# A change to a kernel

A Trainium2 kernel in raw Bass. Each change is traced through the code before it is run; then its result is given, and at the end why.

## The inputs

From the reference program:

~~~python
kernel_name = 'mk_lm_tower_d1_tok_ids1024_r4_8efcdd'
~~~

The reference program's inputs, by name, type and shape:

~~~text
x: int32 [1, 2048]
L0_tok_weight: float32 [32000, 256]
L0_attn_wq: float32 [256, 256]
L0_attn_wk: float32 [256, 256]
L0_attn_wv: float32 [256, 256]
L0_attn_out_w: float32 [256, 256]
L0_attn_out_b: float32 [256]
L0_ffn_Wr: float32 [256, 8]
L0_ffn_br: float32 [8]
L0_ffn_W_up: float32 [4, 256, 682]
L0_ffn_b_up: float32 [4, 682]
L0_ffn_W_down: float32 [8, 682, 256]
L0_ffn_b_down: float32 [8, 256]
~~~

## The kernel

This version passes the check below. Parts that the changes do not touch are left out, as marked.

~~~python
import concourse.bass as bass
from concourse import mybir
from contextlib import ExitStack
P = 128
S, D, H, DH = 2048, 256, 16, 16
VOCAB = 32000
E, F, GS = 8, 682, 2
NT = S // P
NC, CW = 4, 512
TC = NT // NC
K2 = D // P
EPS = 1e-5
PER_EXPERT = S // E
FT = -(-F // P)
FL = F - (FT - 1) * P
TW = 2000
TABLE_COLS = VOCAB * D // P
NCHUNK = TABLE_COLS // TW
RING = 8
AUX = 14
ALIBI = 12
KROWS = AUX + 6 * DH
Q_PART = [0, 0, 0, 1, 1, 2]
K_PART = [0, 1, 2, 0, 1, 0]
GH = 4
PAIRS = H // GH // 2
UNITS = 2 * sum(4 * c + 4 for c in range(NC))
STEPS = UNITS // 2
DIAGS = 2 * 4 * NC
SR, PR = 3, 5
SAFE = 30.0
ROUND_UP = 1.02
RING_CREDIT = RING
PV_CREDIT, EXP_CREDIT = 3, 3
LAG = 2
LEVELS = [28, 24, 20, 16, 12, 8, 4, 0]
def tower_kernel(nc, x, tok_weight, wq, wk, wv, out_w, out_b, Wr, br, W_up, b_up, W_down, b_down,
# ... lines 38 to 41 left out
    ALU = mybir.AluOpType
    ACT = mybir.ActivationFunctionType
    X = mybir.AxisListType.X
    ctx = ExitStack()
    with ctx:
        def sb(name, shape, dt):
            return ctx.enter_context(nc.sbuf_tensor(name, shape, dt))
        def sem(name):
            return ctx.enter_context(nc.semaphore(name))
        region_a = sb("region_a", [P, 16384], fp32)
        region_b = sb("region_b", [P, 12288], fp32)
        probs = sb("probs", [P, PR, 2 * CW], fp32)
        v_all = sb("v_all", [P, NT, H, DH + 1], fp32)
        v_grp = sb("v_grp", [P, 2, NT, GH, DH + 1], fp32)
        attn = sb("attn", [P, NT, D], fp32)
# ... lines 57 to 59 left out
        keep_sb = sb("keep_sb", [P, P], fp32)
# ... lines 61 to 65 left out
        o_sb = sb("o_sb", [P, CW], fp32)
# ... lines 67 to 101 left out
        rinv = small[:, 208:224]
# ... lines 103 to 116 left out
        ps = ctx.enter_context(nc.psum_tensor("ps", [P, 8, 512], fp32))
# ... lines 118 to 154 left out
        slow_in = sem("slow_in")
        slow_pos = sem("slow_pos")
        slow_scores = sem("slow_scores")
        slow_read = sem("slow_read")
        slow_trans = sem("slow_trans")
        slow_step = sem("slow_step")
        slow_shift = sem("slow_shift")
        opnd_in = [sem(f"opnd_in{b}") for b in range(2)]
        recip_step = sem("recip_step")
        pos_copied = sem("pos_copied")
        vg_ready = sem("vg_ready")
        score_done = sem("score_done")
        exp_done = sem("exp_done")
        masked = sem("masked")
        pv_done = sem("pv_done")
        o_copied = sem("o_copied")
        o_trans = sem("o_trans")
        o_normed = sem("o_normed")
# ... lines 173 to 244 left out
        eq_sum = sel[:, 1617:1618]
        sel_sum = sel[:, 1618:1619]
        zero_row = sel[:, 1620:1748]
        resid = sel[:, 1748:1876].rearrange("p (e t) -> p e t", e=E)
        token_sb = sel[:, 1880:1896].bitcast(bf16)
        y_sb = v_grp[:, :, :, :, :].rearrange("p a b c d -> p (a b c d)")[:, 0:1024].rearrange(
            "p (b m d) -> p b m d", b=2, m=2)
        lists = v_grp[:, :, :, :, :].rearrange("p a b c d -> p (a b c d)")[:, 1024:1200]
        list_f = lists[:, 0:80].rearrange("p (n v) -> p n v", n=2 * E)
        list_id = lists[:, 80:96].bitcast(u32)
        list_idf = lists[:, 96:112]
        list_g = lists[:, 112:128]
        block = ctx.enter_context(nc.Block())
        @block.sync
        def _(sp):
            with nc.allow_non_contiguous_dma(reason="a token per partition"):
                sp.dma_start(ids[:, :], x.rearrange("a (t p) -> p (a t)", p=P).bitcast(u32)).then_inc(load_ids, 16)
            sp.dma_start(ident[:, :], identity).then_inc(load_const, 16)
            sp.dma_start(keep_sb[:, :], keep).then_inc(load_const, 16)
            sp.dma_start(head_sb[:, :, :], head_rows).then_inc(load_const, 16)
            sp.dma_start(out_b_row, out_b.rearrange("(a n) -> a n", a=1)).then_inc(load_const, 16)
            sp.dma_start(wr_sb[:, :, :], Wr.rearrange("(k p) e -> p k e", p=P)).then_inc(load_const, 16)
            sp.dma_start(br_row, br.rearrange("(a n) -> a n", a=1)).then_inc(load_const, 16)
            for w, src in enumerate((wq, wk, wv, out_w)):
                sp.dma_start(w_raw[:, w, :, :], src.rearrange("(k p) n -> p k n", p=P)).then_inc(load_w, 16)
            table = tok_weight.rearrange("(p r) d -> p (r d)", p=P)
            with sp.Fori(0, NCHUNK // RING) as it:
                for s in range(RING):
                    sp.wait_ge(table_used, it * RING + s + 1 + RING_CREDIT - RING)
                    sp.dma_start(ring[:, s, :], table[:, bass.ds((it * RING + s) * TW, TW)]).then_inc(table_in[s], 16)
            sp.wait_ge(table_used, NCHUNK + RING_CREDIT)
            sp.dma_start(cos_sb, cos_t).then_inc(rope_in, 16)
# ... lines 277 to 282 left out
            with sp.If(sp.value_load(flag[0:1, 0:1]) != 0):
                sp.dma_start(key_sb, key_pos).then_inc(slow_pos, 16)
                sp.dma_start(q_pos, query_pos).then_inc(slow_pos, 16)
                with sp.Fori(0, PAIRS) as it:
                    for h in range(2 * GH):
                        sp.wait_ge(slow_scores, it * (2 * GH * NT) + h * NT)
                        head = it * (2 * GH) + h
                        sp.dma_start(slow_k[0:AUX, :], aux_k[bass.ds(head, 1), :, :].rearrange("a r n -> (a r) n")).then_inc(slow_in, 16)
                        sp.dma_start(slow_q[0:ALIBI, :], aux_q[bass.ds(head, 1), :, :].rearrange("a r n -> (a r) n")).then_inc(slow_in, 16)
                        sp.dma_start(slow_q[ALIBI:AUX, :], shift_lo[0:2, :]).then_inc(slow_in, 16)
                        for r in range(6):
                            at = AUX + r * DH
                            sp.dma_start(slow_k[at:at + DH, :], parts[h * DH:(h + 1) * DH, 1, K_PART[r], bass.ds(it, 1), :].rearrange("p a n -> p (a n)")).then_inc(slow_in, 16)
                            sp.dma_start(slow_q[at:at + DH, :], parts[h * DH:(h + 1) * DH, 0, Q_PART[r], bass.ds(it, 1), :].rearrange("p a n -> p (a n)")).then_inc(slow_in, 16)
                sp.wait_ge(slow_shift, 1)
                for a in range(2):
# ... lines 299 to 302 left out
            with sp.Fori(0, PAIRS) as it:
                for b in range(2):
                    sp.wait_ge(score_done, it * ((b + 1) * UNITS))
                    for j in range(GH):
                        head = it * (2 * GH) + (b * GH + j)
                        sp.dma_start(opnd[0:AUX, b, 0, j, :], aux_k[bass.ds(head, 1), :, :].rearrange("a r n -> (a r) n")).then_inc(opnd_in[b], 16)
                        sp.dma_start(opnd[0:ALIBI, b, 1, j, :], aux_q[bass.ds(head, 1), :, :].rearrange("a r n -> (a r) n")).then_inc(opnd_in[b], 16)
                        sp.dma_start(opnd[ALIBI:AUX, b, 1, j, :], shifts[:, bass.ds(head, 1), :].rearrange("r a n -> r (a n)")).then_inc(opnd_in[b], 16)
                        p0 = b * GH * DH + j * DH
                        for r in range(6):
                            at = AUX + r * DH
                            sp.dma_start(opnd[at:at + DH, b, 0, j, :], parts[p0:p0 + DH, 1, K_PART[r], bass.ds(it, 1), :].rearrange("p a n -> p (a n)")).then_inc(opnd_in[b], 16)
                            sp.dma_start(opnd[at:at + DH, b, 1, j, :], parts[p0:p0 + DH, 0, Q_PART[r], bass.ds(it, 1), :].rearrange("p a n -> p (a n)")).then_inc(opnd_in[b], 16)
            sp.wait_ge(score_done, (2 * PAIRS - 1) * UNITS)
            for g in range(E // GS):
                sp.dma_start(w_up_sb[:, g, :, :], W_up[g].rearrange("(k p) f -> p k f", p=P)).then_inc(w_up_in, 16)
                with nc.allow_non_contiguous_dma(reason="a bias per partition"):
                    sp.dma_start(b_up_sb[:, g, 0:FT - 1], b_up[g, 0:(FT - 1) * P].rearrange("(t p) -> p t", p=P)).then_inc(w_up_in, 16)
                    sp.dma_start(b_up_sb[0:FL, g, FT - 1:FT], b_up[g, (FT - 1) * P:F].rearrange("(p a) -> p a", a=1)).then_inc(w_up_in, 16)
            sp.wait_ge(opnd_in[0], 16 * 15 * GH * PAIRS)
            sp.wait_ge(opnd_in[1], 16 * 15 * GH * PAIRS)
            for e in range(E):
                sp.dma_start(w_down_sb[:, e, 0:FT - 1, :], W_down[e, 0:(FT - 1) * P, :].rearrange("(t p) d -> p t d", p=P)).then_inc(w_down_in, 16)
# ... lines 326 to 335 left out
            for t in range(NT):
                sp.wait_ge(x2_ready, t + 1)
                sp.dma_start(out_v[:, t, :], attn[:, t, :]).then_inc(h2_out, 16)
                sp.dma_start(x2_v[:, t, :], x2_sb[:, t, :]).then_inc(x2_out, 16)
            sp.wait_ge(h2_out, 16 * NT)
        def scatter(pool, e):
            if e == 0:
                pool.wait_ge(h2_out, 16 * NT)
            else:
                pool.wait_ge(y_out[(e - 1) % 2], 32 * ((e - 1) // 2 + 1))
            for m in range(2):
                pool.wait_ge(y_ready, 2 * e + m + 1)
                pool.indirect_dma_start(out.rearrange("a s d -> (a s) d"), bass.IndirectOffsetOnAxis(ap=list_id[:, 2 * e + m:2 * e + m + 1], axis=0), y_sb[:, e % 2, m, :], None, compute_op=ALU.add).then_inc(y_out[e % 2], 16)
        @block.gpsimd
        def _(pool):
            pool.memset(eps_col, EPS).then_inc(ones_set, 1)
            pool.memset(ones_col, 1.0).then_inc(ones_set, 1)
            pool.memset(ones_row, 1.0).then_inc(ones_set, 1)
            pool.memset(o_sb[:, 0:P], 1.0).then_inc(ones_set, 1)
            pool.wait_ge(load_ids, 16)
            for t in range(NT):
                pool.indirect_dma_start(attn[:, t, :], None, tok_weight, bass.IndirectOffsetOnAxis(ap=ids[:, t:t + 1], axis=0)).then_inc(rows_in, 16)
            pool.wait_ge(w_trans, 4)
            pool.memset(v_all[:, :, :, DH:DH + 1], 1.0).then_inc(v_ones, 1)
            for n in range(2 * NC):
                pool.wait_ge(roped_mul, 2 * n + 2)
                if n >= 2:
                    pool.wait_ge(part_dve, 2 * (n - 2) + 2)
                    pool.wait_ge(squared, n - 1)
                r = rope_f[:, 2 + n % 2, :, :]
                pool.tensor_tensor(out=r[:, 0, :], in0=rope_a[:, 0, :], in1=rope_a[:, 1, :], op=ALU.subtract).then_inc(roped, 1)
                pool.tensor_tensor(out=r[:, 1, :], in0=rope_b[:, 0, :], in1=rope_b[:, 1, :], op=ALU.add).then_inc(roped, 1)
            with pool.Fori(0, PAIRS) as it:
                for b in range(2):
                    if b == 0:
                        pool.wait_ge(v_copied, 2 * NC)
                    pool.wait_ge(pv_done, it * ((b + 1) * STEPS) + PV_CREDIT)
                    pool.tensor_copy(v_grp[:, b, :, :, :], v_all[:, :, bass.ds(it * (2 * GH) + b * GH, GH), :]).then_inc(vg_ready, 1)
            for e in range(E):
                pool.wait_ge(list_ready, e + 1)
                if e == 0:
                    pool.wait_ge(x2_out, 16 * NT)
                if e >= 2:
                    pool.wait_ge(tok_trans, e - 1)
                for m in range(2):
                    pool.indirect_dma_start(tok_rows[:, e % 2, m, :], None, x2_rows, bass.IndirectOffsetOnAxis(ap=list_id[:, 2 * e + m:2 * e + m + 1], axis=0)).then_inc(tok_in[e % 2], 16)
                if e >= 1:
                    scatter(pool, e - 1)
            scatter(pool, E - 1)
            for b in range(2):
                pool.wait_ge(y_out[b], 32 * (E // 2))
        @block.scalar
        def _(act):
            act.wait_ge(w_trans, 4)
            for w in range(4):
                act.activation(w_t[:, w, :, :], ps[:, w, :].rearrange("p (k n) -> p k n", k=K2), ACT.Copy, scale=0.25 if w == 0 else 1.0).then_inc(w_copied, 1)
            with act.Fori(0, NCHUNK // RING) as it:
                for s in range(RING):
                    act.wait_ge(table_in[s], it * 16 + 16)
                    act.activation(ring[:, s, :], ring[:, s, :], ACT.Abs, accum_out=abs_sum[:, bass.ds(it * RING + s, 1)]).then_inc(table_used, 1)
            act.wait_ge(ones_set, 4)
            act.wait_ge(var_ready, 1)
            act.activation(rstd, mv[:, :, 1], ACT.Sqrt, scale=c2, bias=eps_col).then_inc(std_ready, 1)
            act.wait_ge(xn_ready, 1)
            for n in range(NC):
                act.wait_ge(x_trans, n + 1)
                for k in range(K2):
# ... lines 403 to 406 left out
                for a in range(2):
                    t = n * TC + 2 * a
                    act.activation(v_all[:, t:t + 2, :, 0:DH], ps[:, 6 + a, :].rearrange("p (t h d) -> p t h d", t=2, h=H), ACT.Copy).then_inc(v_copied, 1)
                for o in range(2):
                    m = 2 * n + o
                    r = rope_f[:, 2 + m % 2, :, :]
                    e = rope_f[:, m % 2, :, :]
                    sl = slice(n * CW, (n + 1) * CW)
                    act.wait_ge(roped, 2 * m + 2)
                    act.activation(parts[:, o, 0, :, sl], r, ACT.Copy).then_inc(part_act, 1)
                    if m >= 1:
                        act.wait_ge(norm_done, m)
                    act.activation(squares, r, ACT.Square).then_inc(squared, 1)
                    act.wait_ge(part_dve, 2 * m + 1)
                    act.activation(parts[:, o, 1, :, sl], e, ACT.Copy).then_inc(part_act, 1)
            act.wait_ge(bound_in, 1)
            act.activation(norm2, norm2, ACT.Sqrt, scale=kmax[0:H, :]).then_inc(bound_ready, 1)
            with act.Fori(0, PAIRS) as it:
                for b in range(2):
                    u = 0
                    for c in range(NC):
                        for kt in range(4 * c + 4):
                            lo = max(0, kt - 4 * c) * P
                            for _ in range(2):
                                n = b * UNITS + u
                                act.wait_ge(score_done, it * (2 * UNITS) + n + 1)
                                act.wait_ge(pv_done, it * (2 * STEPS) + (n - PR) // 2 + 1 + PV_CREDIT)
                                act.activation(probs[:, n % PR, :].rearrange("p (j n) -> p j n", j=2)[:, :, lo:CW],
                                               ps[:, 2 * (u % SR):2 * (u % SR) + 2, lo:CW], ACT.Exp).then_inc(exp_done, 1)
                                u += 1
            for t in range(NT):
                act.wait_ge(at_trans, t + 1)
                if t >= 1:
                    act.wait_ge(y_done, t)
                act.activation(a_t[:, :, :], ps[:, 0, 0:256].rearrange("p (k n) -> p k n", k=K2), ACT.Copy).then_inc(at_copied, 1)
                act.wait_ge(var2_ready, t + 1)
                act.activation(rstd[:, t:t + 1], mv[:, t, 1:2], ACT.Sqrt, bias=eps_col).then_inc(std2_ready, 1)
                act.wait_ge(x2_trans, t + 1)
# ... lines 445 to 452 left out
            for e in range(E):
                for t in range(FT):
                    n = FL if t == FT - 1 else P
                    act.wait_ge(up_done, e * FT + t + 1)
                    if t == 0 and e >= 2:
                        act.wait_ge(down_done, 2 * (e - 1))
                    if e == 0 and t == 0:
                        act.wait_ge(mid_ones, 1)
                    act.activation(mid[0:n, e % 2, t, :], ps[0:n, 2 + t % 2, 0:256], ACT.Silu, bias=b_up_sb[0:n, e // GS, t:t + 1]).then_inc(mid_ready, 1)
        def expert_tok(dve, e):
            dve.wait_ge(tok_trans, e + 1)
            if e >= 2:
                dve.wait_ge(up_done, (e - 1) * FT)
            dve.tensor_copy(tok_t[:, e % 2, :, :], ps[:, 0, :].rearrange("p (k n) -> p k n", k=K2)).then_inc(tok_copied, 1)
        @block.vector
        def _(dve):
            steps = [0]
            def link(ins):
                steps[0] += 1
                ins.then_inc(dve_step, 1)
                dve.wait_ge(dve_step, steps[0])
            dve.memset(credits[:, 0:1], 0.0).then_inc(table_used, RING_CREDIT)
            dve.memset(credits[:, 1:2], 0.0).then_inc(pv_done, PV_CREDIT)
            dve.memset(credits[:, 2:3], 0.0).then_inc(exp_done, EXP_CREDIT)
            dve.wait_ge(table_used, NCHUNK + RING_CREDIT)
            dve.tensor_reduce(out=total, in_=abs_sum, op=ALU.add, axis=X).then_inc(sums_done, 1)
# ... lines 479 to 503 left out
            for n in range(NC):
                sl = slice(n * CW, (n + 1) * CW)
                for o in range(2):
# ... lines 507 to 511 left out
                    for buf, c_of, s_of in ((rope_a, q1, q2), (rope_b, q2, q1)):
                        dve.tensor_tensor(out=buf[:, 0, :], in0=c_of, in1=cos_sb[:, sl], op=ALU.mult)
                        dve.tensor_tensor(out=buf[:, 1, :], in0=s_of, in1=sin_sb[:, sl], op=ALU.mult).then_inc(roped_mul, 1)
                    r = rope_f[:, 2 + m % 2, :, :]
                    e = rope_f[:, m % 2, :, :]
# ... lines 517 to 521 left out
                    dve.wait_ge(norm_done, m + 1)
                    dst = norm2 if o == 0 else norm2k
                    dve.tensor_copy(dst[:, sl], ps[0:H, o, :]).then_inc(norm_copied, 1)
            dve.wait_ge(norm_copied, 2 * NC)
            link(dve.tensor_reduce(out=kmax[0:H, :], in_=norm2k, op=ALU.max, axis=X))
            dve.tensor_scalar(kmax[0:H, :], kmax[0:H, :], ROUND_UP * ROUND_UP, None, ALU.mult).then_inc(bound_in, 1)
            dve.wait_ge(bound_ready, 1)
            link(dve.tensor_scalar(shift_hi, norm2, -1.0, None, ALU.mult))
            dve.memset(shift_lo, 0.0).then_inc(shift_ready, 1)
            link(dve.tensor_reduce(out=within[0:H, :], in_=norm2, op=ALU.max, axis=X))
            dve.tensor_scalar(within[0:H, :], within[0:H, :], SAFE, None, ALU.is_le).then_inc(within_ready, 1)
            dve.wait_ge(within_sum, 1)
            dve.tensor_scalar(flag[:, :], ps[0:1, 7, 0:1], -1.0, float(H), ALU.mult, ALU.add).then_inc(flag_ready, 1)
            dve.wait_ge(flag_ready, 1)
            with dve.If(dve.value_load(flag[0:1, 0:1]) != 0):
                dve.wait_ge(slow_pos, 32)
                with dve.Fori(0, PAIRS) as it:
                    for h in range(2 * GH):
                        with dve.Fori(0, NT) as t:
                            n = it * (2 * GH * NT) + (t + h * NT)
                            dve.wait_ge(slow_scores, n + 1)
                            dve.wait_ge(slow_read, n * 4)
                            dve.tensor_scalar(slow_s, key_sb, q_pos, -1e30, ALU.is_gt, ALU.mult).then_inc(slow_read, 1)
                            dve.wait_ge(slow_read, n * 4 + 1)
                            dve.tensor_tensor(out=slow_s, in0=slow_s, in1=ps[:, 0:4, :].rearrange("p a n -> p (a n)"), op=ALU.add).then_inc(slow_read, 1)
                            dve.wait_ge(slow_read, n * 4 + 2)
                            dve.tensor_reduce(out=true_max[:, bass.ds(n, 1)], in_=slow_s, op=ALU.max, axis=X).then_inc(slow_read, 1)
                            dve.wait_ge(slow_read, n * 4 + 3)
                            dve.tensor_scalar(q_pos, q_pos, float(P), None, ALU.add).then_inc(slow_read, 1)
                        dve.wait_ge(slow_read, it * (2 * GH * NT * 4) + (h + 1) * NT * 4)
                        dve.tensor_scalar(q_pos, q_pos, -float(S), None, ALU.add).then_inc(slow_step, 1)
                        dve.wait_ge(slow_step, it * (2 * GH) + h + 1)
                dve.wait_ge(slow_trans, 1)
                mt = ps[:, 0, 0:2 * P].rearrange("p (a n) -> p a n", a=2)
                dve.tensor_scalar(max_rows, mt, -1.0, None, ALU.mult).then_inc(slow_step, 1)
                dve.wait_ge(slow_step, H + 1)
                dve.tensor_copy(max_hi, max_rows).then_inc(slow_step, 1)
                dve.wait_ge(slow_step, H + 2)
                dve.tensor_tensor(out=max_lo, in0=max_rows, in1=max_hi, op=ALU.subtract).then_inc(slow_shift, 1)
            with dve.Fori(0, PAIRS) as it:
                for b in range(2):
                    u = d = 0
                    for c in range(NC):
                        def finish(cc, bb, itv):
                            k = bb * NC + cc
                            dve.wait_ge(o_trans, itv * (2 * NC) + k + 1)
                            tr = ps[:, 7, :].rearrange("p (t j d) -> p t j d", t=4, j=GH)
                            dve.reciprocal(rinv.rearrange("p (t j) -> p t j", t=4), tr[:, :, :, DH]).then_inc(recip_step, 1)
                            dve.wait_ge(recip_step, itv * (2 * NC) + k + 1)
                            dst = attn[:, 4 * cc:4 * cc + 4, bass.ds(itv * (2 * GH * DH) + bb * GH * DH, GH * DH)].rearrange("p t (j d) -> p t j d", j=GH)
                            dve.tensor_tensor(out=dst, in0=tr[:, :, :, 0:DH], in1=rinv.rearrange("p (t j a) -> p t j a", t=4, a=1).to_broadcast([P, 4, GH, DH]), op=ALU.mult).then_inc(o_normed, 1)
                        for kt in range(4 * c + 4):
                            for _ in range(2):
                                n = b * UNITS + u
                                if kt >= 4 * c:
                                    lo = (kt - 4 * c) * P
                                    dve.wait_ge(exp_done, it * (2 * UNITS) + n + 1 + EXP_CREDIT)
                                    pv = probs[:, n % PR, :].rearrange("p (j n) -> p j n", j=2)[:, :, lo:lo + P]
                                    dve.tensor_tensor(out=pv, in0=pv, in1=keep_sb[:, :].rearrange("p (a n) -> p a n", a=1).to_broadcast([P, 2, P]), op=ALU.min).then_inc(masked, 1)
                                u += 1
                        k = b * NC + c
                        dve.wait_ge(pv_done, it * (2 * STEPS) + b * STEPS + u // 2 + PV_CREDIT)
                        dve.wait_ge(o_trans, it * (2 * NC) + k)
                        dve.tensor_copy(o_sb[:, :], ps[:, 6, :]).then_inc(o_copied, 1)
                        finish(c, b, it)
            for t in range(NT):
                dve.wait_ge(y_done, t + 1)
                dve.wait_ge(at_copied, t + 1)
                link(dve.scalar_tensor_tensor(out=attn[:, t, :], in0=tern[:, t, :], scalar=cval, in1=ps[:, 1, 0:256], op0=ALU.mult, op1=ALU.add))
                steps[0] += 1
                dve.bn_stats(out=stats[:, t, :], in_=attn[:, t, :]).then_inc(dve_step, 1)
                dve.wait_ge(dve_step, steps[0])
                dve.bn_aggr(out=mv[:, t, :], in_=stats[:, t, :]).then_inc(var2_ready, 1)
                dve.wait_ge(std2_ready, t + 1)
                link(dve.reciprocal(rinv[:, t:t + 1], rstd[:, t:t + 1]))
                link(dve.scalar_tensor_tensor(out=nbias[:, t:t + 1], in0=mv[:, t, 0:1], scalar=-1.0, in1=rinv[:, t:t + 1], op0=ALU.mult, op1=ALU.mult))
                dve.tensor_scalar(x2_sb[:, t, :], attn[:, t, :], rinv[:, t:t + 1], nbias[:, t:t + 1], ALU.mult, ALU.add).then_inc(x2_ready, 1)
                dve.wait_ge(logit_done, t + 1)
                dve.tensor_copy(logits[:, t, :], ps[:, 3, 0:E]).then_inc(logit_copied, 1)
            dve.wait_ge(logit_copied, NT)
            link(dve.tensor_reduce(out=lmax, in_=logits, op=ALU.max, axis=X))
            wide = lambda a: a.rearrange("p (t a) -> p t a", a=1).to_broadcast([P, NT, E])
            dve.tensor_tensor(out=logits, in0=logits, in1=wide(lmax), op=ALU.subtract).then_inc(logit_copied, 1)
            dve.wait_ge(expd, 1)
            link(dve.tensor_reduce(out=lsum, in_=logits, op=ALU.add, axis=X))
            link(dve.reciprocal(lsum, lsum))
            dve.tensor_tensor(out=soft.rearrange("p e t -> p t e"), in0=logits, in1=wide(lsum), op=ALU.mult).then_inc(soft_ready, 1)
            dve.wait_ge(soft_ready, 1)
            dve.tensor_copy(soft_rep.rearrange("p t (e s) -> p t e s", e=E), soft.rearrange("p e (t a) -> p t e a", a=1).to_broadcast([P, NT, E, P // E])).then_inc(soft_ready, 1)
            dve.wait_ge(sel_const, 16 * 5)
            link(dve.tensor_copy(values[:, :, :, 0:2], token_sb.rearrange("p (t a v) -> p t a v", t=NT, a=1).to_broadcast([P, NT, E, 2])))
            vv = values.rearrange("p t e v -> p e t v")
            link(dve.tensor_copy(vv[:, :, :, 2], soft))
# ... lines 615 to 647 left out
            dve.wait_ge(pos_copied, 1)
            def expert_out(e):
                for m in range(2):
                    dve.wait_ge(down_done, 2 * e + m + 1)
                    if e >= 2 and m == 0:
                        dve.wait_ge(y_out[e % 2], 32 * (e // 2))
                    dve.tensor_scalar(y_sb[:, e % 2, m, :], ps[:, 4 + m, 0:256], list_g[:, 2 * e + m:2 * e + m + 1], None, ALU.mult).then_inc(y_ready, 1)
            for e in range(E):
                for t in range(NT):
# ... lines 657 to 677 left out
        def _(pe):
# ... lines 679 to 686 left out
            pe.wait_ge(ones_set, 4)
            pe.matmul(ps[:, 7, 0:1], o_sb[:, 0:P], total, start=True, stop=True).then_inc(total_done, 1)
            pe.wait_ge(xn_ready, 1)
            pe.wait_ge(w_copied, 4)
            def norms(n):
                for o in range(2):
                    pe.wait_ge(squared, 2 * n + o + 1)
                    for k in range(K2):
                        last = pe.matmul(ps[0:H, o, :], head_sb[:, k, :], squares[:, k, :], start=(k == 0), stop=(k == K2 - 1))
                    last.then_inc(norm_done, 1)
            for n in range(NC):
                sl = slice(n * CW, (n + 1) * CW)
                if n >= 1:
# ... lines 700 to 715 left out
                    for k in range(K2):
                        last = pe.matmul(ps[:, 6 + t // 2, (t % 2) * D:(t % 2 + 1) * D], x_t[:, k, (n * TC + t) * P:(n * TC + t + 1) * P], w_t[:, 2, k, :], start=(k == 0), stop=(k == K2 - 1))
                last.then_inc(v_done, 1)
                norms(n)
            pe.wait_ge(norm_copied, 2 * NC)
            pe.wait_ge(v_copied, 2 * NC)
            pe.wait_ge(within_ready, 1)
            pe.matmul(ps[0:1, 7, 0:1], within[0:H, :], ones_col[0:H, :], start=True, stop=True).then_inc(within_sum, 1)
            pe.wait_ge(flag_ready, 1)
            with pe.If(pe.value_load(flag[0:1, 0:1]) != 0):
                with pe.Fori(0, PAIRS) as it:
                    for h in range(2 * GH):
                        pe.wait_ge(slow_in, it * (16 * 15 * 2 * GH) + 16 * 15 * (h + 1))
                        with pe.Fori(0, NT) as t:
                            pe.wait_ge(slow_read, it * (2 * GH * NT * 4) + (t * 4 + h * NT * 4))
                            for a in range(4):
                                last = pe.matmul(ps[:, a, :], slow_q[:, bass.ds(t * P, P)], slow_k[:, a * CW:(a + 1) * CW], start=True, stop=True)
                            last.then_inc(slow_scores, 1)
                pe.wait_ge(slow_read, H * NT * 4)
                for a in range(2):
                    last = pe.transpose(ps[:, 0, a * P:(a + 1) * P], true_max[:, a * P:(a + 1) * P], ident[:, :])
                last.then_inc(slow_trans, 1)
            with pe.Fori(0, PAIRS) as it:
                todo = []
                for b in range(2):
                    u = 0
                    for c in range(NC):
                        for kt in range(4 * c + 4):
                            todo.append((b, c, kt, u))
                            u += 2
                diag_count = [0]
                def scores(b, c, kt, u):
                    lo = max(0, kt - 4 * c) * P
                    if u == 0:
                        pe.wait_ge(opnd_in[b], it * (16 * 15 * GH) + 16 * 15 * GH)
                    for a in range(2):
                        n = b * UNITS + u + a
                        v = u + a
                        last_use = v - SR if v >= SR else -1 - (UNITS - 1 - v) % SR
                        pe.wait_ge(exp_done, it * (2 * UNITS) + b * UNITS + last_use + 1 + EXP_CREDIT)
                        for j in range(2):
                            last = pe.matmul(ps[:, 2 * ((u + a) % SR) + j, lo:CW],
                                             opnd[0:KROWS, b, 0, 2 * a + j, kt * P:(kt + 1) * P],
                                             opnd[0:KROWS, b, 1, 2 * a + j, c * CW + lo:(c + 1) * CW], start=True, stop=True)
                        last.then_inc(score_done, 1)
                def weigh(b, c, kt, u):
                    lo = max(0, kt - 4 * c) * P
                    n = b * UNITS + u
                    k = b * NC + c
                    if u == 0:
                        pe.wait_ge(vg_ready, it * 2 + b + 1)
                    if kt == 0:
                        pe.wait_ge(o_copied, it * (2 * NC) + k)
                    pe.wait_ge(exp_done, it * (2 * UNITS) + n + 2 + EXP_CREDIT)
                    if kt >= 4 * c:
                        diag_count[0] += 2
                        pe.wait_ge(masked, it * (2 * DIAGS) + diag_count[0])
                    for j in range(GH):
                        pv = probs[:, (n + j // 2) % PR, (j % 2) * CW + lo:(j % 2 + 1) * CW]
                        last = pe.matmul(ps[32 * j:32 * j + DH + 1, 6, lo:CW], v_grp[:, b, kt, j, :], pv,
                                         start=(kt == 0), stop=(kt == 4 * c + 3))
                    last.then_inc(pv_done, 1)
                def back(k):
                    pe.wait_ge(o_copied, it * (2 * NC) + k + 1)
                    pe.wait_ge(o_normed, it * (2 * NC) + k)
                    for t in range(4):
                        last = pe.transpose(ps[:, 7, t * P:(t + 1) * P], o_sb[:, t * P:(t + 1) * P], ident[:, :])
                    last.then_inc(o_trans, 1)
                backs = []
                for i in range(len(todo) + LAG):
                    if i < len(todo):
                        scores(*todo[i])
                    if backs:
                        back(backs.pop(0))
                    if i >= LAG:
                        b, c, kt, u = todo[i - LAG]
                        weigh(b, c, kt, u)
                        if kt == 4 * c + 3:
                            backs.append(b * NC + c)
                back(backs.pop(0))
            pe.wait_ge(exp_done, 2 * PAIRS * UNITS + EXP_CREDIT)
            pe.wait_ge(o_normed, 2 * PAIRS * NC)
            for t in range(NT):
                if t >= 1:
                    pe.wait_ge(at_copied, t)
                for k in range(K2):
                    last = pe.transpose(ps[:, 0, k * P:(k + 1) * P], attn[:, t, k * P:(k + 1) * P], ident[:, :])
                last.then_inc(at_trans, 1)
                pe.wait_ge(at_copied, t + 1)
# ... lines 805 to 824 left out
            pe.wait_ge(sel_const, 16 * 5)
            for r in range(len(LEVELS)):
                pe.wait_ge(counted, r + 1)
                pe.matmul(ps[:, 5, 0:1], same_sb, enough, start=True, stop=True).then_inc(digit_done, 1)
# ... lines 829 to 837 left out
            pe.wait_ge(w_down_in, 16 * 3 * E)
            def make_list(e):
                if e == 0:
                    pe.wait_ge(pos_copied, 1)
                if e >= 1:
                    pe.wait_ge(list_ready, e)
                for t in range(NT):
                    n = e * NT + t
                    pe.wait_ge(hot_ready, n + 1)
                    for m in range(2):
                        last = pe.matmul(ps[:, 6 + m, 16:21], hot[:, n % 8, m * P:(m + 1) * P], values[:, t, e, :], start=(t == 0), stop=(t == NT - 1))
                    last.then_inc(hot_used, 1)
            def expert(e):
                pe.wait_ge(tok_in[e % 2], 32 * (e // 2 + 1))
                if e >= 1:
# ... lines 853 to 879 left out
_INS = ['x', 'L0_tok_weight', 'L0_attn_wq', 'L0_attn_wk', 'L0_attn_wv', 'L0_attn_out_w', 'L0_attn_out_b',
        'L0_ffn_Wr', 'L0_ffn_br', 'L0_ffn_W_up', 'L0_ffn_b_up', 'L0_ffn_W_down', 'L0_ffn_b_down']
def constants():
    import numpy as np
    import ml_dtypes
    bf = ml_dtypes.bfloat16
    f32 = np.float32
    half = D // 2
    freqs = (f32(1.0) / np.power(f32(10000.0), np.arange(half, dtype=f32) / f32(half))).astype(f32)
    ang = (np.arange(S, dtype=f32)[None, :] * freqs[:, None]).astype(f32)
    pos = np.arange(S)
    slopes = np.array([2.0 ** (-8.0 * (i + 1) / H) for i in range(H)]).astype(f32)
    aux_k = np.zeros((H, AUX, S), f32)
    aux_q = np.zeros((H, ALIBI, S), f32)
    left = slopes.astype(np.float64)
    for part in range(3):
        s = left.astype(bf).astype(np.float64)
        left = left - s
        wide = np.repeat(s[:, None], S, 1)
        for n, place in enumerate((pos // P * P, pos % P)):
            row = 4 * part + 2 * n
            aux_k[:, row], aux_q[:, row] = place, wide
            aux_k[:, row + 1], aux_q[:, row + 1] = wide, -place
    aux_k[:, ALIBI:] = 1.0
    p, n = np.arange(P)[:, None], np.arange(P)[None, :]
    head_rows = np.zeros((P, K2, H), f32)
    for k in range(K2):
        head_rows[np.arange(P), k, k * (H // K2) + np.arange(P) // DH] = 1.0
    slots = P // E
    same = (p // slots == n // slots)
    slot_bits = np.stack([np.minimum(np.arange(P) % slots, (1 << (32 - s)) // 4 if s > 24 else slots) << s for s in LEVELS], 1)
    return {
        'cos_t': np.cos(ang.astype(np.float64)).astype(f32),
        'sin_t': np.sin(ang.astype(np.float64)).astype(f32),
        'aux_k': aux_k.astype(bf),
        'aux_q': aux_q.astype(bf),
        'identity': np.eye(P, dtype=f32),
        'identity_h': np.eye(P, dtype=f32).astype(bf),
        'keep': np.where(p <= n, f32(3e38), f32(0)).astype(f32),
        'head_rows': head_rows.astype(bf),
        'same_expert': same.astype(f32),
        'later_slices': (same & (p < n)).astype(f32),
        'slot_bits': slot_bits.astype(np.int32),
        'counting': np.broadcast_to(np.arange(PER_EXPERT, dtype=f32), (P, PER_EXPERT)).astype(bf),
        'token_parts': np.stack([np.broadcast_to(np.arange(NT), (P, NT)), np.broadcast_to(np.arange(P)[:, None], (P, NT))], -1).reshape(P, 2 * NT).astype(bf),
        'key_pos': np.broadcast_to(np.arange(S, dtype=f32), (P, S)).copy(),
        'query_pos': np.arange(P, dtype=f32)[:, None].copy(),
    }
def build(nc, arrays, mybir_):
    args = [nc.dram_tensor(f"in_{n}_dram", a.shape, mybir_.dt.from_np(a.dtype), kind="ExternalInput").ap()
            for n, a in arrays.items()]
    out = nc.dram_tensor("out_0_dram", (1, S, D), mybir_.dt.float32, kind="ExternalOutput").ap()
    shifts = nc.dram_tensor("shifts_dram", (2, H, S), mybir_.dt.bfloat16, kind="Internal").ap()
    x2_rows = nc.dram_tensor("x2_rows_dram", (S, D), mybir_.dt.float32, kind="Internal").ap()
    tower_kernel(nc, *args, out, shifts, x2_rows)
def kernel(**inputs):
    import numpy as _np
    import concourse.bacc as _bacc
    from concourse import mybir as _mybir
    from concourse.bass_utils import run_bass_kernel_spmd as _run
    nc = _bacc.Bacc("TRN2", target_bir_lowering=False, num_devices=1)
    arrays = {n: _np.ascontiguousarray(inputs[n]) for n in _INS}
    arrays.update(constants())
    build(nc, arrays, _mybir)
    r = _run(nc, [{f"in_{n}_dram": a for n, a in arrays.items()}], core_ids=[0])
    return r.results[0]["out_0_dram"]
~~~

## The check

Each version is built for the chip and then run in the instruction-level simulator with its race detector on. The run must end, and the outputs must be finite and agree with the reference within bounds. A version can fail by a data race, a semaphore race, a deadlock, NaN or inf, wrong values, a read of memory that it has not written, or a refusal by the build. The simulator fills memory that was never written with NaN and refuses most reads of bytes that still belong to an earlier tile. The race detector takes semaphore waits and drains, with what follows from them, as order. Queue order serves between TensorE's matmuls and transposes, except in the row-tile case below; on another engine it does not order a compute instruction's write after an earlier compute instruction's read, whatever the distance. It also counts as data races, when nothing orders them, two engines on one PSUM bank and 32-partition quadrant, reads included; two matmuls from different row tiles of one tiling mode into one bank and quadrant; and two Pool instructions in which different Q7 cores both read or both write the same 16 partitions, the cores being counted from each operand's start partition. A wait on an engine's compute instruction covers its earlier compute instructions. Most reads of SBUF or PSUM bytes last written under another tensor's name are refused, padding included.

## Change 1, to the kernel above

~~~diff
--- before.py
+++ after.py
@@ -254,6 +254,13 @@
         list_id = lists[:, 80:96].bitcast(u32)
         list_idf = lists[:, 96:112]
         list_g = lists[:, 112:128]
+        plan = []
+        for b in range(2):
+            u = 0
+            for c in range(NC):
+                for kt in range(4 * c + 4):
+                    plan.append((b, c, kt, u))
+                    u += 2
         block = ctx.enter_context(nc.Block())
         @block.sync
         def _(sp):
@@ -423,13 +430,17 @@
             act.activation(norm2, norm2, ACT.Sqrt, scale=kmax[0:H, :]).then_inc(bound_ready, 1)
             with act.Fori(0, PAIRS) as it:
                 for b in range(2):
-                    u = 0
+                    u = diag = 0
                     for c in range(NC):
                         for kt in range(4 * c + 4):
                             lo = max(0, kt - 4 * c) * P
                             for _ in range(2):
                                 n = b * UNITS + u
-                                act.wait_ge(score_done, it * (2 * UNITS) + n + 1)
+                                if kt < 4 * c:
+                                    act.wait_ge(score_done, it * (2 * UNITS) + n + 1)
+                                else:
+                                    diag += 1
+                                    act.wait_ge(masked, it * (2 * DIAGS) + b * DIAGS + diag)
                                 act.wait_ge(pv_done, it * (2 * STEPS) + (n - PR) // 2 + 1 + PV_CREDIT)
                                 act.activation(probs[:, n % PR, :].rearrange("p (j n) -> p j n", j=2)[:, :, lo:CW],
                                                ps[:, 2 * (u % SR):2 * (u % SR) + 2, lo:CW], ACT.Exp).then_inc(exp_done, 1)
@@ -540,6 +551,7 @@
                         with dve.Fori(0, NT) as t:
                             n = it * (2 * GH * NT) + (t + h * NT)
                             dve.wait_ge(slow_scores, n + 1)
+                            dve.wait_ge(slow_step, it * (2 * GH) + h)
                             dve.wait_ge(slow_read, n * 4)
                             dve.tensor_scalar(slow_s, key_sb, q_pos, -1e30, ALU.is_gt, ALU.mult).then_inc(slow_read, 1)
                             dve.wait_ge(slow_read, n * 4 + 1)
@@ -550,7 +562,7 @@
                             dve.tensor_scalar(q_pos, q_pos, float(P), None, ALU.add).then_inc(slow_read, 1)
                         dve.wait_ge(slow_read, it * (2 * GH * NT * 4) + (h + 1) * NT * 4)
                         dve.tensor_scalar(q_pos, q_pos, -float(S), None, ALU.add).then_inc(slow_step, 1)
-                        dve.wait_ge(slow_step, it * (2 * GH) + h + 1)
+                dve.wait_ge(slow_step, H)
                 dve.wait_ge(slow_trans, 1)
                 mt = ps[:, 0, 0:2 * P].rearrange("p (a n) -> p a n", a=2)
                 dve.tensor_scalar(max_rows, mt, -1.0, None, ALU.mult).then_inc(slow_step, 1)
@@ -559,31 +571,39 @@
                 dve.wait_ge(slow_step, H + 2)
                 dve.tensor_tensor(out=max_lo, in0=max_rows, in1=max_hi, op=ALU.subtract).then_inc(slow_shift, 1)
             with dve.Fori(0, PAIRS) as it:
-                for b in range(2):
-                    u = d = 0
-                    for c in range(NC):
-                        def finish(cc, bb, itv):
-                            k = bb * NC + cc
-                            dve.wait_ge(o_trans, itv * (2 * NC) + k + 1)
-                            tr = ps[:, 7, :].rearrange("p (t j d) -> p t j d", t=4, j=GH)
-                            dve.reciprocal(rinv.rearrange("p (t j) -> p t j", t=4), tr[:, :, :, DH]).then_inc(recip_step, 1)
-                            dve.wait_ge(recip_step, itv * (2 * NC) + k + 1)
-                            dst = attn[:, 4 * cc:4 * cc + 4, bass.ds(itv * (2 * GH * DH) + bb * GH * DH, GH * DH)].rearrange("p t (j d) -> p t j d", j=GH)
-                            dve.tensor_tensor(out=dst, in0=tr[:, :, :, 0:DH], in1=rinv.rearrange("p (t j a) -> p t j a", t=4, a=1).to_broadcast([P, 4, GH, DH]), op=ALU.mult).then_inc(o_normed, 1)
-                        for kt in range(4 * c + 4):
-                            for _ in range(2):
-                                n = b * UNITS + u
-                                if kt >= 4 * c:
-                                    lo = (kt - 4 * c) * P
-                                    dve.wait_ge(exp_done, it * (2 * UNITS) + n + 1 + EXP_CREDIT)
-                                    pv = probs[:, n % PR, :].rearrange("p (j n) -> p j n", j=2)[:, :, lo:lo + P]
-                                    dve.tensor_tensor(out=pv, in0=pv, in1=keep_sb[:, :].rearrange("p (a n) -> p a n", a=1).to_broadcast([P, 2, P]), op=ALU.min).then_inc(masked, 1)
-                                u += 1
-                        k = b * NC + c
-                        dve.wait_ge(pv_done, it * (2 * STEPS) + b * STEPS + u // 2 + PV_CREDIT)
-                        dve.wait_ge(o_trans, it * (2 * NC) + k)
-                        dve.tensor_copy(o_sb[:, :], ps[:, 6, :]).then_inc(o_copied, 1)
-                        finish(c, b, it)
+                def mask(i):
+                    b, c, kt, u = plan[i]
+                    if kt < 4 * c:
+                        return
+                    lo = (kt - 4 * c) * P
+                    for v in (u, u + 1):
+                        dve.wait_ge(score_done, it * (2 * UNITS) + b * UNITS + v + 1)
+                        tile = ps[:, 2 * (v % SR):2 * (v % SR) + 2, lo:lo + P]
+                        dve.tensor_tensor(out=tile, in0=tile, in1=keep_sb[:, :].rearrange("p (a n) -> p a n", a=1).to_broadcast([P, 2, P]), op=ALU.min).then_inc(masked, 1)
+                def evacuate(i):
+                    b, c, kt, u = plan[i]
+                    dve.wait_ge(pv_done, it * (2 * STEPS) + i + 1 + PV_CREDIT)
+                    dve.wait_ge(o_trans, it * (2 * NC) + b * NC + c)
+                    dve.tensor_copy(o_sb[:, :], ps[:, 6, :]).then_inc(o_copied, 1)
+                def divide(k):
+                    b, c = k // NC, k % NC
+                    dve.wait_ge(o_trans, it * (2 * NC) + k + 1)
+                    tr = ps[:, 7, :].rearrange("p (t j d) -> p t j d", t=4, j=GH)
+                    inverse = rinv.rearrange("p (t j) -> p t j", t=4)
+                    dve.reciprocal(inverse, tr[:, :, :, DH]).then_inc(recip_step, 1)
+                    dve.wait_ge(recip_step, it * (2 * NC) + k + 1)
+                    dst = attn[:, 4 * c:4 * c + 4, bass.ds(it * (2 * GH * DH) + b * GH * DH, GH * DH)].rearrange("p t (j d) -> p t j d", j=GH)
+                    dve.tensor_tensor(out=dst, in0=tr[:, :, :, 0:DH], in1=rinv.rearrange("p (t j a) -> p t j a", t=4, a=1).to_broadcast([P, 4, GH, DH]), op=ALU.mult).then_inc(o_normed, 1)
+                ended = []
+                for i in range(len(plan) + LAG):
+                    if i < len(plan):
+                        mask(i)
+                    if ended:
+                        divide(ended.pop(0))
+                    if i >= LAG and plan[i - LAG][2] == 4 * plan[i - LAG][1] + 3:
+                        evacuate(i - LAG)
+                        ended.append(plan[i - LAG][0] * NC + plan[i - LAG][1])
+                divide(ended.pop(0))
             for t in range(NT):
                 dve.wait_ge(y_done, t + 1)
                 dve.wait_ge(at_copied, t + 1)
@@ -725,8 +745,8 @@
             with pe.If(pe.value_load(flag[0:1, 0:1]) != 0):
                 with pe.Fori(0, PAIRS) as it:
                     for h in range(2 * GH):
-                        pe.wait_ge(slow_in, it * (16 * 15 * 2 * GH) + 16 * 15 * (h + 1))
                         with pe.Fori(0, NT) as t:
+                            pe.wait_ge(slow_in, it * (16 * 15 * 2 * GH) + 16 * 15 * (h + 1))
                             pe.wait_ge(slow_read, it * (2 * GH * NT * 4) + (t * 4 + h * NT * 4))
                             for a in range(4):
                                 last = pe.matmul(ps[:, a, :], slow_q[:, bass.ds(t * P, P)], slow_k[:, a * CW:(a + 1) * CW], start=True, stop=True)
@@ -736,14 +756,6 @@
                     last = pe.transpose(ps[:, 0, a * P:(a + 1) * P], true_max[:, a * P:(a + 1) * P], ident[:, :])
                 last.then_inc(slow_trans, 1)
             with pe.Fori(0, PAIRS) as it:
-                todo = []
-                for b in range(2):
-                    u = 0
-                    for c in range(NC):
-                        for kt in range(4 * c + 4):
-                            todo.append((b, c, kt, u))
-                            u += 2
-                diag_count = [0]
                 def scores(b, c, kt, u):
                     lo = max(0, kt - 4 * c) * P
                     if u == 0:
@@ -767,9 +779,6 @@
                     if kt == 0:
                         pe.wait_ge(o_copied, it * (2 * NC) + k)
                     pe.wait_ge(exp_done, it * (2 * UNITS) + n + 2 + EXP_CREDIT)
-                    if kt >= 4 * c:
-                        diag_count[0] += 2
-                        pe.wait_ge(masked, it * (2 * DIAGS) + diag_count[0])
                     for j in range(GH):
                         pv = probs[:, (n + j // 2) % PR, (j % 2) * CW + lo:(j % 2 + 1) * CW]
                         last = pe.matmul(ps[32 * j:32 * j + DH + 1, 6, lo:CW], v_grp[:, b, kt, j, :], pv,
@@ -782,13 +791,13 @@
                         last = pe.transpose(ps[:, 7, t * P:(t + 1) * P], o_sb[:, t * P:(t + 1) * P], ident[:, :])
                     last.then_inc(o_trans, 1)
                 backs = []
-                for i in range(len(todo) + LAG):
-                    if i < len(todo):
-                        scores(*todo[i])
+                for i in range(len(plan) + LAG):
+                    if i < len(plan):
+                        scores(*plan[i])
                     if backs:
                         back(backs.pop(0))
                     if i >= LAG:
-                        b, c, kt, u = todo[i - LAG]
+                        b, c, kt, u = plan[i - LAG]
                         weigh(b, c, kt, u)
                         if kt == 4 * c + 3:
                             backs.append(b * NC + c)
@@ -915,7 +924,7 @@
         'aux_q': aux_q.astype(bf),
         'identity': np.eye(P, dtype=f32),
         'identity_h': np.eye(P, dtype=f32).astype(bf),
-        'keep': np.where(p <= n, f32(3e38), f32(0)).astype(f32),
+        'keep': np.where(p <= n, f32(3e38), f32(-1e9)).astype(f32),
         'head_rows': head_rows.astype(bf),
         'same_expert': same.astype(f32),
         'later_slices': (same & (p < n)).astype(f32),
~~~

### Trace

1. Hunks, in order.
- `plan`: a Python list of (b, c, kt, u), built before the block. It has 2 × 40 = 80 entries.
- Scalar: on diagonal units the wait changes from `score_done` to `masked`.
- Slow path, vector: the `slow_step` wait moves into the `t` loop, and `slow_step >= H` is added after the loops.
- Vector attention loop: the mask moves from `probs` (SBUF) to score banks 0-5 of `ps`. The evacuation (bank 6 to `o_sb`) and the division (bank 7 to `attn`) are re-interleaved with LAG = 2.
- Slow path, tensor: the `slow_in` wait moves inside the `t` loop.
- Tensor: `todo`, `diag_count` and the `masked` wait go; `plan` is used.
- `keep`: the dropped entries become -1e9 instead of 0.

2. Constants. UNITS = 2·(4+8+12+16) = 80, STEPS = 40, DIAGS = 32, PAIRS = 2, SR = 3, PR = 5. Entry i of `plan` has u = 2·(i mod 40) and b = i // 40, the order `todo` had. The new loop names b, c, kt, u in the enclosing function hide none of the printed parameters, and the inner functions bind their own. Some signature lines are left out.

3. Mask operand legality. `tile = ps[:, 2 * (v % SR):2 * (v % SR) + 2, lo:lo + P]` is [128, 2, 128] fp32, both `in0` and `out`; `keep_sb` is broadcast to the same shape from SBUF. The Trainium skill's page on PSUM allows VectorE one tensor input from PSUM and 4-byte writes there; this has exactly one such input, and fp32. Bytes: `scores` writes `lo:CW` of both banks, with lo at most 384, so lo:lo+128 is inside what was written. The first wait, `score_done >= it*160 + b*80 + v + 1`, names exactly unit v's matmuls.

4. Do the values survive the new order? Stationary is the key side, so partition = key and column = query; `p <= n` keeps key ≤ query as before. A kept score is min(s, 3e38) = s. A dropped one becomes -1e9, and its Exp is 0, the number that the old minimum with 0 gave. Columns past lo+128 are wholly causal and unmasked in both versions. Every query keeps its diagonal key, so the ones column does not gain an empty sum from this change.

5. Scalar counts. `diag` starts at 0 for each b and is incremented before its wait: first diagonal unit of it = 0, b = 0 waits for 1; the last for 32; b = 1 starts at 33; it = 1, b = 0 at 65. `mask` increments once per diagonal unit in plan order, 64 per pair. The counts agree. Only the vector engine increments `masked`, and it does so after its `score_done` wait, so Exp still follows the matmul.

6. Bank conflicts in banks 0-5. Can tensor overwrite a bank while the mask uses it? `scores` for v waits on `exp_done` of `last_use`, and Exp of a diagonal unit waited on `masked`, so the mask is finished too. Wrap: v = 0 gives -1 - 79%3 = -2, covering unit 78 (slot 0); v = 1 gives -1, unit 79 (slot 1); v = 2 gives -3, unit 77 (slot 2). Can scalar and vector meet? Vector on unit v uses slot v%3, and Exp reads that slot only after `masked` (this unit) or before `scores` reused it (unit v-3). Neighbouring units have other banks. Closed by those waits.

7. The removed tensor wait on `masked`. Vector no longer touches `probs`, so `weigh` needs Exp only: `exp_done >= it*160 + n + 2 + EXP_CREDIT` covers both units. Reuse of a `probs` slot still waits on `pv_done`, (n-5)//2 + 1 steps.

8. Evacuation. `evacuate(i)` waits for `it*80 + i + 1 + 3`. For the first chunk i = 3, so 4 steps plus credit; old: u//2 = 4. Last: i = 79, 80 steps. The next chunk's `weigh` at kt = 0 waits `o_copied >= it*8 + k`, so bank 6 is not overwritten during the copy. `o_sb` is rewritten after `o_trans >= it*8 + k`, meaning back(k-1) has read it.

9. Division. `rinv` is rewritten after an earlier vector read. Is that ordered, since queue order does not count here? `divide(k)` waits for `o_trans` k+1; back(k) waited for `o_normed >= it*8 + k`, which is divide(k-1). The inner read of `rinv` waits on `recip_step`. Bank 7 is held by the same two waits.

10. Deadlock by hand. Tensor at trip i: scores(i), back, weigh(i-2). Vector: mask(i), divide, evacuate(i-2). Early trips: scores(0) and (1) need Exp of units 0 at most; unit 0 is diagonal and needs mask(0), which vector does first. Chunk 0 ends at step 3: weigh(3) and evacuate(3) at i = 5. mask(5) before it needs scores(5), which needs Exp of units 7 and 8; these need pv_done of 2 steps, weigh(1) at i = 3. At i = 6 tensor does scores(6), then back(0), which needs evacuate(3); vector does mask(6) (nothing for c = 1, kt = 2), then divide(0). weigh(4), kt = 0, needs that same copy.

11. General trip: scores(i) needs Exp of unit 2i-2, hence mask(i-1) and weigh(i-4), both from earlier trips. evacuate(i-2) needs weigh(i-2), which needs Exp of unit 2i-3, mask(i-2) and pv_done of i-3 steps, weigh(i-4). At i = 40, unit 79 needs 38 steps, weigh(37) at trip 39. Tail: i = 81 evacuates 79, then one divide against one back. No cycle appears, and the next pair starts with both lists empty.

12. Slow path. The last `q_pos` subtraction for head h-1 increments `slow_step` to it*8 + h; the new wait at the next head's first read asks for that value. For it = h = 0 it is 0. After the loops `H` = 16 = 2·8 holds before the H+1 increment. The `slow_in` wait repeats one value for 16 trips, and SP loads head h+1 only after `slow_scores` shows head h finished.

13. Lost orders. Does vector still know `keep_sb` is loaded without its `exp_done` wait? Its setup waits and the tensor setup are partly left out; vector still waits on `bound_ready` from scalar and on `score_done`. Afterwards tensor enters bank 0 after all `exp_done` and `o_normed`, which covers every mask.

14. Weighing. No fault follows from the printed lines. The riskiest access is the in-place minimum in the score banks between tensor and scalar; `act.wait_ge(masked, ...)` together with the `last_use` wait on `exp_done` closes it. The forecast is a pass, with remaining doubt in unseen setup lines.

Verdict before the run: it passes the check (chance of passing: 90 in 100).

### Result

The version passed the check.

## Why change 1 passed

A near version deadlocked:

~~~text
DeadlockException: Deadlock detected!
simulate(): machine quiescent with 25 timeline(s) still parked — deadlock:
  Core 0: DVE waits for PE, PE waits for ACT, ACT waits for DVE.
  The program has branches, so an instruction said to be still to come may never run.
  Core 0: DVE is stuck at I-3700 (EventSemaphore, just before kernel.py:589): pv_done (Sem159) is 42 and must be >= 43. PE I-5177 (Matmult, kernel.py:775) adds 1 on each pass of its loop, and PE is stuck in that loop at I-5784; 79 more instructions would add to it.
[cut]
~~~

From that version to this one (the hunks that bear on the fault; 3 others are left out):

~~~diff
--- before.py
+++ after.py
@@ -255,4 +255,11 @@
         list_idf = lists[:, 96:112]
         list_g = lists[:, 112:128]
+        plan = []
+        for b in range(2):
+            u = 0
+            for c in range(NC):
+                for kt in range(4 * c + 4):
+                    plan.append((b, c, kt, u))
+                    u += 2
         block = ctx.enter_context(nc.Block())
         @block.sync
@@ -564,29 +572,37 @@
                 dve.tensor_tensor(out=max_lo, in0=max_rows, in1=max_hi, op=ALU.subtract).then_inc(slow_shift, 1)
             with dve.Fori(0, PAIRS) as it:
-                for b in range(2):
-                    u = d = 0
-                    for c in range(NC):
-                        def finish(cc, bb, itv):
-                            k = bb * NC + cc
-                            dve.wait_ge(o_trans, itv * (2 * NC) + k + 1)
-                            tr = ps[:, 7, :].rearrange("p (t j d) -> p t j d", t=4, j=GH)
-                            dve.reciprocal(rinv.rearrange("p (t j) -> p t j", t=4), tr[:, :, :, DH]).then_inc(recip_step, 1)
-                            dve.wait_ge(recip_step, itv * (2 * NC) + k + 1)
-                            dst = attn[:, 4 * cc:4 * cc + 4, bass.ds(itv * (2 * GH * DH) + bb * GH * DH, GH * DH)].rearrange("p t (j d) -> p t j d", j=GH)
-                            dve.tensor_tensor(out=dst, in0=tr[:, :, :, 0:DH], in1=rinv.rearrange("p (t j a) -> p t j a", t=4, a=1).to_broadcast([P, 4, GH, DH]), op=ALU.mult).then_inc(o_normed, 1)
-                        for kt in range(4 * c + 4):
-                            for _ in range(2):
-                                n = b * UNITS + u
-                                if kt >= 4 * c:
-                                    lo = (kt - 4 * c) * P
-                                    dve.wait_ge(score_done, it * (2 * UNITS) + n + 1)
-                                    pv = ps[:, 2 * (u % SR):2 * (u % SR) + 2, lo:lo + P]
-                                    dve.tensor_tensor(out=pv, in0=pv, in1=keep_sb[:, :].rearrange("p (a n) -> p a n", a=1).to_broadcast([P, 2, P]), op=ALU.min).then_inc(masked, 1)
-                                u += 1
-                        k = b * NC + c
-                        dve.wait_ge(pv_done, it * (2 * STEPS) + b * STEPS + u // 2 + PV_CREDIT)
-                        dve.wait_ge(o_trans, it * (2 * NC) + k)
-                        dve.tensor_copy(o_sb[:, :], ps[:, 6, :]).then_inc(o_copied, 1)
-                        finish(c, b, it)
+                def mask(i):
+                    b, c, kt, u = plan[i]
+                    if kt < 4 * c:
+                        return
+                    lo = (kt - 4 * c) * P
+                    for v in (u, u + 1):
+                        dve.wait_ge(score_done, it * (2 * UNITS) + b * UNITS + v + 1)
+                        tile = ps[:, 2 * (v % SR):2 * (v % SR) + 2, lo:lo + P]
+                        dve.tensor_tensor(out=tile, in0=tile, in1=keep_sb[:, :].rearrange("p (a n) -> p a n", a=1).to_broadcast([P, 2, P]), op=ALU.min).then_inc(masked, 1)
+                def evacuate(i):
+                    b, c, kt, u = plan[i]
+                    dve.wait_ge(pv_done, it * (2 * STEPS) + i + 1 + PV_CREDIT)
+                    dve.wait_ge(o_trans, it * (2 * NC) + b * NC + c)
+                    dve.tensor_copy(o_sb[:, :], ps[:, 6, :]).then_inc(o_copied, 1)
+                def divide(k):
+                    b, c = k // NC, k % NC
+                    dve.wait_ge(o_trans, it * (2 * NC) + k + 1)
+                    tr = ps[:, 7, :].rearrange("p (t j d) -> p t j d", t=4, j=GH)
+                    inverse = rinv.rearrange("p (t j) -> p t j", t=4)
+                    dve.reciprocal(inverse, tr[:, :, :, DH]).then_inc(recip_step, 1)
+                    dve.wait_ge(recip_step, it * (2 * NC) + k + 1)
+                    dst = attn[:, 4 * c:4 * c + 4, bass.ds(it * (2 * GH * DH) + b * GH * DH, GH * DH)].rearrange("p t (j d) -> p t j d", j=GH)
+                    dve.tensor_tensor(out=dst, in0=tr[:, :, :, 0:DH], in1=rinv.rearrange("p (t j a) -> p t j a", t=4, a=1).to_broadcast([P, 4, GH, DH]), op=ALU.mult).then_inc(o_normed, 1)
+                ended = []
+                for i in range(len(plan) + LAG):
+                    if i < len(plan):
+                        mask(i)
+                    if ended:
+                        divide(ended.pop(0))
+                    if i >= LAG and plan[i - LAG][2] == 4 * plan[i - LAG][1] + 3:
+                        evacuate(i - LAG)
+                        ended.append(plan[i - LAG][0] * NC + plan[i - LAG][1])
+                divide(ended.pop(0))
             for t in range(NT):
                 dve.wait_ge(y_done, t + 1)
~~~

The easiest place to break is the crossing from b = 0 to b = 1. There the tensor engine issues `scores(40)` and `scores(41)` before `weigh(39)`, and units 80 to 87 are diagonal again, so Exp now waits on `masked`.

In the near version the vector engine finished all of chunk c = 3, evacuation included, before any b = 1 mask. The message fits: `pv_done` is 42 and must be >= 43, which is 40 steps plus `PV_CREDIT` 3, with `weigh(39)` missing. Likely the rest of the cycle, whose semaphores the message does not name, is this: `scores(41)`, v = 3, needs the Exp of unit 80 (`last_use` = 0), and that Exp waits for `masked` from the stuck vector engine. Inside one b the next chunk opens with unmasked steps, so the crossing is the exposed place.

The passing loop calls `mask(i)` before `evacuate(i - LAG)`. At trip 41 masks 40 and 41 precede `evacuate(39)`, so unit 80 gets its Exp and `weigh(39)` can issue. The kernel before the change also evacuated chunk c = 3 before any b = 1 mask, but its Exp waited on `score_done`, not `masked`. The deciding rule comes from the code: each engine stops at its waits in program order. The message confirms the three-engine cycle.

On a chip. No chip run of this version is shown, and a pass in the simulator leaves that open.

The trace in hindsight. The forecast was right. Step 11 decided it: `scores(i)` needs `mask(i-1)` and `weigh(i-4)`, both from earlier trips. That covers the crossing, although it does not spell out trip 41, where the near version stopped.

Step 10 is false in "mask(5) before it needs scores(5)": `plan[5]` is c = 1, kt = 1, so `kt < 4 * c` holds and `mask(5)` returns without a wait. Its conclusion stands.

Step 13 leaned on left-out setup lines for the load of `keep_sb`, as did step 2 for the signature names; the pass settles both for the simulator. Whether the slow path of step 12 was taken is not printed, so its execution is not shown.

To carry over. When a mask moves ahead of Exp in a software-pipelined kernel, check at each boundary that the masks for score steps issued ahead come before the vector engine's wait on the delayed PV step, especially where the next group opens with diagonal tiles.
